# A change to a kernel

A Trainium2 kernel in raw Bass. Each change is traced through the code before it is run; then its result is given, and at the end why.

## The inputs

From the reference program:

~~~python
kernel_name = 'mk_recurrent_d1_jaxref_r2_9564ea'
_drawn_inputs = setup_inputs
def setup_inputs(seed: int=0):
    np.random.seed(seed)
    _w = jnp.asarray
    def _L0_attn_setup():
        import jax, jax.numpy as jnp
        import numpy as np
        D_MODEL = 1024
        N_HEADS = 16
        HEAD_DIM = D_MODEL // N_HEADS
        SCALE = HEAD_DIM ** (-0.5)
        key = jax.random.key(seed)
        ks = jax.random.split(key, 9)
        B, L, D = (4, 2048, D_MODEL)
        s = 1.0 / np.sqrt(D)
        inp = {'x': jax.random.normal(ks[0], (B, L, D), dtype=jnp.float32)}
        inp['Wq'] = jax.random.normal(ks[1], (D, D), dtype=jnp.float32) * s
        inp['bq'] = jnp.zeros((D,), dtype=jnp.float32)
        inp['Wk'] = jax.random.normal(ks[2], (D, D), dtype=jnp.float32) * s
        inp['bk'] = jnp.zeros((D,), dtype=jnp.float32)
        inp['Wv'] = jax.random.normal(ks[3], (D, D), dtype=jnp.float32) * s
        inp['bv'] = jnp.zeros((D,), dtype=jnp.float32)
        inp['Wo'] = jax.random.normal(ks[4], (D, D), dtype=jnp.float32) * s
        inp['bo'] = jnp.zeros((D,), dtype=jnp.float32)
        return inp
    _L0_attn_in = _L0_attn_setup()
    def _L0_ffn_setup():
        import jax, jax.numpy as jnp
        import numpy as np
        E = 8
        K = 2
        CAP = 256
        H = 1024
        F = 4096
        key = jax.random.key(seed)
        ks = jax.random.split(key, 6)
        inp = {'hidden_states': jax.random.normal(ks[0], (2, 512, H), jnp.float32), 'router_w': jax.random.normal(ks[1], (E, H), jnp.float32) * (0.01 / np.sqrt(H)), 'w1': jax.random.normal(ks[2], (F, H), jnp.float32) * (1.0 / np.sqrt(H)), 'b1': jax.random.normal(ks[3], (F,), jnp.float32) * 0.01, 'w2': jax.random.normal(ks[4], (H, F), jnp.float32) * (1.0 / np.sqrt(F)), 'b2': jax.random.normal(ks[5], (H,), jnp.float32) * 0.01}
        return inp
    _L0_ffn_in = _L0_ffn_setup()
    _d = {'L0_attn_x': _L0_attn_in['x'], 'L0_attn_Wq': _L0_attn_in['Wq'], 'L0_attn_bq': _L0_attn_in['bq'], 'L0_attn_Wk': _L0_attn_in['Wk'], 'L0_attn_bk': _L0_attn_in['bk'], 'L0_attn_Wv': _L0_attn_in['Wv'], 'L0_attn_bv': _L0_attn_in['bv'], 'L0_attn_Wo': _L0_attn_in['Wo'], 'L0_attn_bo': _L0_attn_in['bo'], 'L0_ffn_router_w': _L0_ffn_in['router_w'], 'L0_ffn_w1': _L0_ffn_in['w1'], 'L0_ffn_b1': _L0_ffn_in['b1'], 'L0_ffn_w2': _L0_ffn_in['w2'], 'L0_ffn_b2': _L0_ffn_in['b2']}
    _x0 = _d['L0_attn_x']
    _d['L0_attn_x'] = jax.random.normal(jax.random.fold_in(jax.random.key(seed), 1), (4, 1024, 1024), dtype=_x0.dtype)
    del _x0
    return _d
def setup_inputs(seed=0):
    import zlib
    import numpy as np
    out = dict(_drawn_inputs(seed))
    spreads = {'L0_attn_bq': (0.0, 0.432),
     'L0_attn_bk': (0.0, 0.333),
     'L0_attn_bv': (0.0, 0.1),
     'L0_attn_bo': (0.0, 2.0)}
    factors = {'L0_ffn_b1': 8.0, 'L0_ffn_b2': 8.0}
    for name, (base, spread) in spreads.items():
        noise = np.random.default_rng([zlib.crc32(name.encode()), seed]).standard_normal(out[name].shape)
        drawn = base * np.exp(spread * noise) if base else spread * noise
        out[name] = jnp.asarray(drawn.astype(out[name].dtype))
    for name, factor in factors.items():
        out[name] = (out[name] * factor).astype(out[name].dtype)
    return out
~~~

## The kernel

This version passes the check below. Parts that the changes do not touch are left out, as marked.

~~~python
from contextlib import ExitStack
import numpy as np
import concourse.bass as bass
from concourse import mybir
F32 = mybir.dt.float32
F16 = mybir.dt.float16
I32 = mybir.dt.int32
U32 = mybir.dt.uint32
ALU = mybir.AluOpType
ACT = mybir.ActivationFunctionType
AX = mybir.AxisListType
ds = bass.ds
# ... lines 13 to 35 left out
PAIRS = 4
# ... lines 37 to 43 left out
A_OF = {1: "11", 2: "12", 3: "S4", 4: "22", 5: "S1", 6: "S2", 7: "S3"}
B_OF = {1: "11", 2: "21", 3: "22", 4: "T4", 5: "T1", 6: "T2", 7: "T3"}
A_NAMES = ("11", "12", "S2", "S1", "S4", "S3", "22")
# ... lines 47 to 64 left out
def build(nc, x, x_t, w_kv, router, w_up, w_down, b_k, b_v, b_q, b_o, b_1, b_2, out):
# ... lines 66 to 76 left out
    with ExitStack() as ctx:
# ... lines 78 to 95 left out
        acc = arena[:, 0:8192].rearrange("p (t c e) -> p t c e", t=PAIRS, c=4)
# ... lines 97 to 127 left out
        UP_AT = {"11": 0, "12": 1, "22": 2, "S1": 0, "S4": 1, "S2": 2, "S3": 3}
# ... lines 129 to 138 left out
        G_STAGE = {"11": 0, "12": 1, "S4": 1, "22": 2, "21": 3, "S3": 3, "S2": 4, "S1": 5}
# ... lines 140 to 177 left out
        before = xnT_f[:, 13568:13568 + P // 2].bitcast(F16)
# ... lines 179 to 211 left out
        bank = [ctx.enter_context(nc.psum_tensor(f"pair{i}", [P, 2 * BLOCK], F32)) for i in range(4)]
# ... lines 213 to 254 left out
        g_sum, g_hi, g_lo = sem("g_sum"), sem("g_hi"), sem("g_lo")
        down_done, down_added = sem("down_done"), sem("down_added")
# ... lines 257 to 260 left out
        fin_stored = [sem(f"fin_stored{i}") for i in range(PAIRS)]
        block = ctx.enter_context(nc.Block())
        INV_XW = 1.0 / (XS * WS)
        INV_XM = 1.0 / (XS * WM)
        def is_attention(n):
            return n % GROUPS >= FFN_GROUPS
        def attention_quad(k):
            return 4 * (k // (2 * GROUPS)) + k % (2 * GROUPS) - 2 * FFN_GROUPS
        def in_line(k):
            return k % 2 == 1 or k // 2 % GROUPS == 0
        def made(k):
            return ("11", "22", "12", "S2", "S1", "S4", "S3") if in_line(k) else DOWN_A_ORDER
        DOWN_A_ORDER = tuple(DOWN_A)
        def made_count(k, name):
            return 7 * k + made(k).index(name) + 1
        def ended_before(k):
            return k - 1 if k % (2 * GROUPS) and (k % 2 == 0 or k % (2 * GROUPS) == 1) else None
        def f_chunk(k, name):
            w = k // 2 % GROUPS
            w = w if w < FFN_GROUPS else w - FFN_GROUPS
            return 4 * w + 2 * (name[1] == "2") + k % 2
        def slots(k, name):
            at = (k // (2 * GROUPS)) * 2 * BLOCK + (name[0] == "2") * BLOCK
            return slice(at, at + BLOCK)
        def downs_under(n):
            if n % GROUPS == GROUPS - 2:
                return {3: (0,), 4: (1,), 5: (2,), 6: (3,)}
            return {3: (0,), 5: (1,)}
        def downs_in(k):
            if k == 0:
                return 0, (0, 1)
            if k % 2 and k < 2 * GROUPS:
                return (k - 1) // 2, {2 * GROUPS - 1: (4, 5, 6), 2 * GROUPS - 3: ()}.get(k, (2, 3))
            if k == 2 * GROUPS - 2:
                return k // 2 - 1, (2, 3, 4, 5, 6)
            return k // 2 - 1, (4, 5, 6) if 0 < k < 2 * GROUPS else ()
        def behind_adds(k):
            return {2 * FFN_GROUPS: (6,), 2 * GROUPS - 2: (5, 6), 2 * GROUPS - 1: (5, 6)}.get(k, ())
# ... lines 299 to 305 stand in the diff
        def other_bank(k):
            return out_bank(1 - k % 2)
        P7_BANK, P4_BANK = out_bank(2), out_bank(3)
        DOWN_IN_CHAIN = (False, True, True, True, True, False, False)
        def down_banks(j, h):
            return bank[h if DOWN_IN_CHAIN[j] else 2 + h]
        def quad_before(n):
            return 2 * n + (1 if n % GROUPS == GROUPS - 1 else 2)
        def scores(u):
            return bank[2][0:EXPERTS + 1, u * BLOCK:(u + 1) * BLOCK]
        def by_token(u):
            n = (BLOCK // P) * (EXPERTS + 1)
            return bank[0][:, u * BLOCK:u * BLOCK + n].rearrange("p (t e) -> p t e", e=EXPERTS + 1)
        TRANSPOSED, KEPT = (bank[1], bank[3]), (bank[2], bank[3])
        def all_chunks(pair):
            return pair[:, :].rearrange("p (c t) -> p c t", c=CH)
        WKV_BEHIND = ((), (), (0,), (1, 2), (3, 4), (5, 6, 7, 8), (9, 10, 11), (12, 13, 14, 15))
        def read_selected(copy, u, s, pair, at, signal):
            c = slice(4 * (s % 2), 4 * (s % 2) + 4)
            both = bank[pair][:, :].rearrange("p (c w t) -> p c w t", c=4, w=2)
            copy(xT[u][:, s // 2, c, :], both[:, :, 0, :])
            copy(xnT[:, s // 2, c, at], both[:, :, 1, :]).then_inc(signal, 1)
        @block.sync
        def _(sp):
            sp.dma_start(rw_f[:, :, 0:EXPERTS], router).then_inc(router_loaded, 16)
            def load_xt(b, half):
                if b >= 2:
                    sp.wait_ge(scores_done if half else xt_half, b - 1)
                c = slice(CH // 2 * half, CH // 2 * (half + 1))
                sp.dma_start(xt_in[b % 2][:, c, :], x_t[b][:, c, :]).then_inc((xt_late if half else xt_loaded)[b % 2], 16)
            def load_wkv(q):
                if q >= WL:
                    sp.wait_ge(wkv_ready, q - WL + 1)
                sp.dma_start(kv_stage[q], w_kv[q]).then_inc(wkv_loaded[q % WL], 16)
            sp.dma_start(xt_in[0][:, 0:2, :], x_t[0][:, 0:2, :]).then_inc(xt_first, 16)
            sp.dma_start(xt_in[0][:, 2:4, :], x_t[0][:, 2:4, :]).then_inc(xt_loaded[0], 16)
            load_xt(0, 1)
            load_xt(1, 0)
# ... lines 344 to 377 left out
            def load_up_op(a):
# ... lines 379 to 382 left out
                if name[0] == "S":
                    stored(sp, UNITS.index(("up", k, 1)) + 1)
                src = (up_sums if name[0] == "S" else w_up)[k, :, UP_AT[name], :]
                sp.dma_start(up_stage[a % US], src).then_inc(up_loaded[a % US], 16)
            def load_down_op(d):
# ... lines 388 to 391 left out
                if name[0] == "T":
                    stored(sp, UNITS.index(("down", n, 3)) + 1)
# ... lines 394 to 413 left out
            def load_down(n):
                for j in range(7):
                    sp.wait_ge(down_done, 28 * (n - 1) + 4 * j + 4)
# ... lines 417 to 438 left out
            def save_x_sum(i, name):
                sp.wait_ge(xsum_lo, 16)
                sp.dma_start(xop_dram[X_NAMES.index(name)], t_stage[:, i]).then_inc(xsum_saved, 16)
# ... lines 442 to 459 left out
            for n in range(GROUPS - 1):
                for j in range(7):
                    save_up(2 * n + 3, (j,))
                    save_down(n + 1, downs_under(n).get(j, ()))
                if n == 0:
                    sp.wait_ge(down_added, 10)
# ... lines 466 to 469 left out
                elif n < GROUPS - 2:
# ... lines 471 to 478 left out
            for j in range(7):
# ... lines 480 to 486 left out
                for h in (HI, LO):
                    src = (xop_dram[X_NAMES.index(name), :, h] if name[0] == "T"
# ... lines 489 to 494 left out
            load_s(0, range(PAIRS))
            sp.wait_ge(down_added, 14 * (GROUPS - 1))
# ... lines 497 to 503 left out
            for n in range(n0, STEPS):
# ... lines 505 to 511 left out
                else:
                    sp.wait_ge(up_done, 7 * QUADS)
                    sp.wait_ge(s_stored, 128)
                    load_s(1, range(PAIRS))
# ... lines 516 to 518 left out
        def _(pool):
# ... lines 520 to 590 left out
            def save_s(n, sums):
                half = n // GROUPS
                for c, added in sums:
                    pool.wait_ge(down_added, 14 * n + added)
                    tile = HALF_TILES * half + PAIRS * (c // 2)
                    e = slice((c % 2) * BLOCK, (c % 2 + 1) * BLOCK)
                    pool.dma_start(s_dram[tile:tile + PAIRS, :, e].rearrange("t p e -> p t e"), acc[:, :, c, :])\
# ... lines 598 to 603 left out
            for i, n in enumerate((0, 1, 2, 3, 4, 5, 6, 8)):
                if n > FFN_GROUPS - 1:
                    save_s(FFN_GROUPS - 1, FIRST_SUMS + LAST_SUMS)
                for p in range(8):
                    pool.wait_ge(down_done, 28 * n + 4 * min(p, 6) + 4)
# ... lines 609 to 616 left out
            def add_rows(half, i):
                st = HALF_TILES * half + i
                pool.wait_ge(fin_ready, HALF_TILES + LAST_TILES.index(i) + 1 if half else i + 1)
                pool.indirect_dma_start(
                    out, bass.IndirectOffsetOnAxis(ap=meta_s[:, st, 0:1].bitcast(U32), axis=0), fs(i, half), None,
                    bounds_check=TOKENS - 1, oob_is_err=False, compute_op=ALU.add).then_inc(fin_stored[i % PAIRS], 16)
            pool.wait_ge(meta_loaded, 16)
            pool.wait_ge(copied, 16 * 64)
            for i in range(PAIRS):
                add_rows(0, i)
            for i in range(PAIRS, HALF_TILES):
                pool.wait_ge(fin_stored[i - PAIRS], 16)
                pool.dma_start(fs(i, 0), s_dram[i]).then_inc(fs_loaded[i], 16)
            for i in range(PAIRS, HALF_TILES):
# ... lines 631 to 634 left out
            for i in range(PAIRS, HALF_TILES):
# ... lines 636 to 638 left out
            for i in range(PAIRS):
                pool.wait_ge(fin_stored[i], 64)
        @block.scalar
        def _(act):
# ... lines 643 to 735 left out
            def high_down(n, j):
                d = 7 * n + j
                act.wait_ge(down_loaded[d % DS], 16 * (d // DS + 1))
                if n:
                    act.wait_ge(down_done, 28 * (n - 1) + 4 * j + 4)
                    act.wait_ge(down_saved[j], 16 * n)
                elif j == 4:
# ... lines 743 to 749 left out
            def keep_p1(k):
                if k:
                    act.wait_ge(quad_sum, 4 * (k - 1) + 3)
                keep_product(k, 0, copy_a, UP.index(1))
            def keep_p16(k):
                if k:
                    act.wait_ge(quad_sum, 4 * (k - 1) + 2)
                keep_product(k, 1, copy_b, UP.index(6))
            def keep_p165(k):
                act.wait_ge(quad_sum, 4 * k + 1)
                keep_product(k, 2, copy_a, UP.index(5))
            KVQS = [(k, i) for k in range(QUADS) if is_attention(k // 2) for i in range(4)]
            KVQ_HALF = len(KVQS) // HALVES
            def load_kvq(a):
                k, i = KVQS[a]
                if a >= KQ:
                    act.wait_ge(ctx_ready, a - KQ + 1)
                name = VALUES[i]
                act.dma_start(kvq[a % KQ], kvs_dram[f_chunk(k, name), :, slots(k, name)]
                              .rearrange("p (r s) -> p r s", r=2)).then_inc(kvq_loaded[a % KQ], 16)
            def value(k, i):
                name = VALUES[i]
                if name == "21":
                    act.wait_ge(up_done, 7 * k + UP.index(3) + 1)
                    if k:
                        act.wait_ge(g_lo, made_count(k - 1, "S3"))
                    src = chain_bank(k)
                else:
                    act.wait_ge(quad_sum, 4 * k + {"11": 1, "22": 3, "12": 4}[name])
                    src = g_block(name)
                col = f_chunk(k, name)
                if is_attention(k // 2):
                    a = 4 * attention_quad(k) + i
                    to = ("S2", "S1")[i % 2]
                    if i < 2:
                        if k:
                            act.wait_ge(g_lo, made_count(k - 1, to))
                    else:
                        act.wait_ge(phi_ready, a - 1)
                    nc.scalar.activation(g_block(to), src, ACT.Exp, bias=bq_c[:, col:col + 1], scale=INV_XM)
                    nc.scalar.activation(g_block(name), src, ACT.Relu, bias=bq_c[:, col:col + 1], scale=INV_XM)\
                      .then_inc(hidden, 1)
                    ahead = a + KQ - 1
                    if a % KVQ_HALF and ahead // KVQ_HALF == a // KVQ_HALF:
                        load_kvq(ahead)
                else:
                    nc.scalar.activation(g_block(name), src, ACT.Gelu, bias=b1_c[:, col:col + 1], scale=INV_XM)\
                      .then_inc(hidden, 1)
# ... lines 798 to 804 stand in the diff
                    act.wait_ge(hidden, 4 * k + VALUES.index(name) + 1)
                if n:
                    act.wait_ge(down_done, 28 * n if in_line(k) else 28 * (n - 1) + 4 * DOWN_A.index(name) + 4)
                nc.scalar.activation(g_ops[:, A_NAMES.index(name), k % 2, HI, :], g_block(name), ACT.Copy,
                                     scale=CS if is_attention(n) else HS).then_inc(g_hi, 1)
            def gate(half, i):
                act.wait_ge(meta_loaded, 16)
                act.wait_ge(fs_loaded[i], 16 * (half + 1))
                nc.scalar.activation(fs(i, half), fs(i, half), ACT.Silu,
                                     scale=meta_s[:, HALF_TILES * half + i, 1:2].bitcast(F32)).then_inc(gate_ready, 1)
            def gate_weights():
                act.wait_ge(scaled, 1)
                nc.scalar.activation(logits[:, :, :], logits[:, :, :], ACT.Exp)
                nc.scalar.activation(prob[:, :, :], prob[:, :, :], ACT.Exp).then_inc(probs_ready, 1)
            for i in range(16):
                high_x_sum(i)
                if i == 1:
                    gate_weights()
            act.wait_ge(x11_saved, 32)
            for i in range(16, 32):
                if i == 24:
                    act.wait_ge(xraw_saved, 32)
                high_x_sum(i)
                if i >= 20 and i % 2 == 0 and i < 30:
                    high_up(0, (i - 20) // 2)
            act.wait_ge(xsum_done, 32)
            for j in (5, 6):
                high_up(0, j)
            def quad(k):
                half, e = k // (2 * GROUPS), ended_before(k)
                ups = half == 0 and (k == 0 or k % 2 == 1 and k < 2 * GROUPS - 1)
                m, downs = downs_in(k)
                keep_p1(k)
                finishing = k == 2 * GROUPS + 1
                if finishing:
                    for i in range(PAIRS):
                        gate(0, i)
                    keep_p16(k)
                if e is not None:
                    for name in ("S2", "S1", "S4", "S3"):
# ... lines 845 to 869 left out
                    high_up(k + 1, 4)
                if in_line(k):
                    high_g(k, "22")
                for j in set(downs[-2:-1]) - set(behind_adds(k)):
                    high_down(m, j)
                value(k, 2)
                if ups:
                    high_up(k + 1, 5)
                if late:
                    value(k, 3)
                if in_line(k):
                    high_g(k, "12")
                if not late:
                    value(k, 3)
                for j in set(downs[-1:]) - set(behind_adds(k)):
                    high_down(m, j)
                if ups:
                    high_up(k + 1, 6)
                if k == 2 * GROUPS + 2:
                    for i in range(PAIRS, HALF_TILES):
                        gate(0, i)
                if k % (2 * GROUPS) == 2 * FFN_GROUPS - 2:
                    if half == 0:
                        act.wait_ge(sums_stored, 16)
                        act.wait_ge(xsum_done, 24)
                        act.wait_ge(meta_ready, 1)
                    for a in range(KQ):
                        load_kvq(KVQ_HALF * half + a)
            def down(n):
                half = n // GROUPS
                last = n % GROUPS == GROUPS - 1
                k = 2 * n + 2
                ups = half == 0 and not last
                if last:
                    for i in behind_adds(2 * n + 1):
                        high_down(n, i)
                    high_g(2 * n + 1, "S2")
                    for name in ("S1", "S4", "S3"):
# ... lines 908 to 914 stand in the diff
                        high_up(2 * n + 3, j)
                        for i in downs_under(n).get(j, ()):
                            high_down(n + 1, i)
            for half in range(HALVES):
                n0 = half * GROUPS
                quad(2 * n0)
                quad(2 * n0 + 1)
                for n in range(n0, n0 + GROUPS):
                    if n < n0 + GROUPS - 1:
                        quad(2 * n + 2)
                    down(n)
                    if n < n0 + GROUPS - 1:
                        quad(2 * n + 3)
            for i in LAST_TILES:
                gate(1, i)
        @block.vector
        def _(dve):
            scratch = [small[:, 0, n:n + 1] for n in range(TILES)]
            for i, (s, n) in enumerate(((logits_read, 2), (proj_read, 4), (win_stored, 32), (tail_stored, 16),
                         (kv_ready, 2), (stage_dve, 2))):
                nc.vector.memset(scratch[i], 0.0).then_inc(s, n)
            dve.wait_ge(const_ready, 1)
            nc.vector.tensor_copy(iota[:, :], iota_i)
            nc.vector.tensor_copy(ident_f, ident[:, 0:EXPERTS + 1]).then_inc(ident_ready, 1)
            own = Chain(dve, dve_route)
            dve.wait_ge(sums_w_done, 1)
            own.link(nc.vector.tensor_scalar(rw_sum[:, :], bank[3][:, 0:EXPERTS], -1.0 / D, None, ALU.mult))
            def stats_x(u, n, loaded):
                dve.wait_ge(kx_loaded[u], loaded)
                for half in range(2):
                    ins = nc.vector.bn_stats(bn[u][:, half, :], x_in[u][:, half * 512:(half + 1) * 512])
                ins.then_inc(stats_ready, 1)
                dve.wait_ge(stats_ready, n)
                apart(dve)
                nc.vector.bn_aggr(mv[u][:, :], bn[u][:, :, :].rearrange("p a b -> p (a b)")).then_inc(var_ready, 1)
                v, h, a, y = (root[u][:, i:i + 1] for i in range(4))
                dve.wait_ge(var_ready, n)
                apart(dve)
# ... lines 953 to 1180 left out
            def low_down(n, j):
                d = 7 * n + j
                dve.wait_ge(down_hi, d + 1)
                nc.vector.scalar_tensor_tensor(down_ring[:, j, :, LO, :], down_stage[d % DS].rearrange("p (c n) -> p c n", c=2),
                                               WM, down_ring[:, j, :, HI, :], ALU.mult, ALU.subtract).then_inc(down_w[j], 16)
# ... lines 1186 to 1206 left out
            def c11(k):
                dve.wait_ge(up_done, 7 * k + UP.index(2) + 1)
                dve.wait_ge(copy_ready, 3 * k + 1)
                nc.vector.tensor_tensor(in_rows(g_block("11")), copy_a, in_rows(other_bank(k)), ALU.add).then_inc(quad_sum, 1)
            def p167(k):
                dve.wait_ge(up_done, 7 * k + UP.index(7) + 1)
                dve.wait_ge(copy_ready, 3 * k + 2)
                if k:
                    dve.wait_ge(g_lo, made_count(k - 1, "S4"))
                nc.vector.tensor_tensor(in_rows(g_block("12")), copy_b, in_rows(P7_BANK), ALU.add).then_inc(quad_sum, 1)
            def c22(k):
                dve.wait_ge(copy_ready, 3 * k + 3)
                nc.vector.tensor_tensor(in_rows(g_block("22")), copy_a, in_rows(P7_BANK), ALU.add).then_inc(quad_sum, 1)
            def c21(k):
                dve.wait_ge(up_done, 7 * k + UP.index(4) + 1)
                dve.wait_ge(quad_sum, 4 * k + 2)
                nc.vector.tensor_tensor(g_block("12"), g_block("12"), P4_BANK, ALU.add).then_inc(quad_sum, 1)
            def phi(k, i):
                v = g_block(VALUES[i])
                dve.wait_ge(hidden, 4 * k + i + 1)
                nc.vector.scalar_tensor_tensor(v, g_block(("S2", "S1")[i % 2]), 1.0, v, ALU.min, ALU.add).then_inc(phi_ready, 1)
            def times_sums(k, i):
                a = 4 * attention_quad(k) + i
                v = g_block(VALUES[i])
                dve.wait_ge(phi_ready, a + 1)
                dve.wait_ge(kvq_loaded[a % KQ], 16 * (a // KQ + 1))
                nc.vector.scalar_tensor_tensor(in_halves(v), in_halves(v), SCALE, kvq[a % KQ],
                                               ALU.mult, ALU.mult).then_inc(ctx_ready, 1)
            def context(k, i):
                if is_attention(k // 2):
                    phi(k, i)
                    times_sums(k, i)
            def value_ready(k, name):
                i = VALUES.index(name) + 1
                if is_attention(k // 2):
                    dve.wait_ge(ctx_ready, 4 * attention_quad(k) + i)
                else:
                    dve.wait_ge(hidden, 4 * k + i)
            def s3(k):
                value_ready(k, "21")
                nc.vector.tensor_tensor(g_block("S3"), g_block("11"), g_block("21"), ALU.subtract).then_inc(g_sum, 1)
            def s2(k):
                dve.wait_ge(g_sum, 4 * k + 1)
                nc.vector.tensor_tensor(g_block("S2"), g_block("22"), g_block("S3"), ALU.subtract).then_inc(g_sum, 1)
            def s4(k):
                dve.wait_ge(g_sum, 4 * k + 2)
# ... lines 1253 to 1258 stand in the diff
                to = g_ops[:, A_NAMES.index(name), k % 2, :, :]
                nc.vector.scalar_tensor_tensor(to[:, LO, :], g_block(name), CS if is_attention(k // 2) else HS,
                                               to[:, HI, :], ALU.mult, ALU.subtract).then_inc(g_lo, 1)
            def add_down(n, j, h):
                dve.wait_ge(down_done, 28 * n + 4 * j + 2 * h + 2)
                half, w, c = n // GROUPS, n % GROUPS, DOWN_INTO[j]
                to = acc[:, 2 * h:2 * h + 2, c, :]
                src = down_banks(j, h)[:, :].rearrange("p (t e) -> p t e", t=2)
                if w in (0, FFN_GROUPS) and j in (0, 2, 3, 4):
                    if w:
                        dve.wait_ge(s_stored, 64 * half + 64)
                    elif half == 0:
                        dve.wait_ge(xsum_saved, 64)
                    else:
                        dve.wait_ge(fin_ready, PAIRS if c < 2 else HALF_TILES)
                    dve.wait_ge(row_loaded, 32 * half + (32 if w else 16))
                    scale = 1.0 / ((CS if w else HS) * WM)
                    bias = b_row[:, (c % 2) * BLOCK:(c % 2 + 1) * BLOCK].unsqueeze(1).to_broadcast((P, 2, BLOCK))
                    ins = nc.vector.scalar_tensor_tensor(to, src, scale, bias, ALU.mult, ALU.add)
                else:
                    dve.wait_ge(down_added, 14 * n + 2 * j + h - 1)
                    scale = 1.0 / ((CS if is_attention(n) else HS) * WM)
                    ins = nc.vector.scalar_tensor_tensor(to, src, scale, to, ALU.mult, ALU.add)
# ... lines 1282 to 1288 stand in the diff
            def result(half, i, part=None):
                if half:
                    dve.wait_ge(gate_ready, HALF_TILES + LAST_TILES.index(i) + 1)
                    dve.wait_ge(down_added, last_at(4 if i < PAIRS else 5 if part == 1 else 6, i % PAIRS) + 1)
                else:
                    dve.wait_ge(gate_ready, i + 1)
                    dve.wait_ge(down_added, 14 * (GROUPS - 1) + (14 if i >= PAIRS else 10))
                row = acc[:, i % PAIRS, 2 * (i // PAIRS):2 * (i // PAIRS) + 2, :].rearrange("p c e -> p (c e)")
                at = slice(0, D) if part is None else slice(part * BLOCK, (part + 1) * BLOCK)
                ins = nc.vector.tensor_tensor(fs(i, half)[:, at], fs(i, half)[:, at], row[:, at], ALU.mult)
                if part != 1:
                    ins.then_inc(fin_ready, 1)
            def quad(k):
                half, e = k // (2 * GROUPS), ended_before(k)
                ups = half == 0 and (k == 0 or k % 2 == 1 and k < 2 * GROUPS - 1)
                m, downs = downs_in(k)
                last = k % (2 * GROUPS) == 2 * GROUPS - 1
# ... lines 1306 to 1313 stand in the diff
                if e is not None:
                    low_g(e, "S4")
                    low_g(e, "S3")
                if ups:
                    low_up(k + 1, 0)
                context(k, 0)
                if ups:
                    low_up(k + 1, 1)
                p167(k)
                finishing = k == 2 * GROUPS + 1
                if finishing:
                    result(0, 0)
                if ups:
                    low_up(k + 1, 2)
                for j in downs[:-3]:
                    low_down(m, j)
                if in_line(k):
                    low_g(k, "11")
                if ups:
                    low_up(k + 1, 3)
                c22(k)
                if finishing:
                    result(0, 1)
                for j in downs[-3:-2]:
                    low_down(m, j)
                context(k, 1)
                if ups:
                    low_up(k + 1, 4)
                c21(k)
                if finishing:
                    result(0, 2)
                if in_line(k):
                    low_g(k, "22")
                for j in set(downs[-2:-1]) - set(behind_adds(k)):
                    low_down(m, j)
                context(k, 2)
                if ups:
                    low_up(k + 1, 5)
                if not last:
                    context(k, 3)
                if finishing:
                    result(0, 3)
                if in_line(k):
                    low_g(k, "12")
                for j in set(downs[-1:]) - set(behind_adds(k)):
                    low_down(m, j)
                if ups:
                    low_up(k + 1, 6)
            def down(n):
                half = n // GROUPS
                last = n % GROUPS == GROUPS - 1
                k = 2 * n + 2
                ups = half == 0 and not last
                for j in range(7):
                    add_down(n, j, 0)
                    low = {3: (0, 1), 4: (2, 3), 5: (4,), 6: (5,)}.get(j, ()) if n == GROUPS else (j - 1,) if j else ()
# ... lines 1370 to 1382 stand in the diff
                        s2(k)
                    if ups:
                        low_up(2 * n + 3, j)
                        for i in downs_under(n).get(j, ()):
                            low_down(n + 1, i)
                if not last:
                    low_g(k, DOWN_A[6])
# ... lines 1390 to 1436 stand in the diff
                quad(2 * n0 + 1)
                for n in range(n0, n0 + GROUPS):
                    if n < n0 + GROUPS - 1:
                        quad(2 * n + 2)
                        down(n)
                        quad(2 * n + 3)
                    else:
                        last_down(n)
        @block.tensor
        def _(pe):
            mm = nc.tensor.matmul
            pe.wait_ge(const_ready, 1)
            pe.wait_ge(router_loaded, 16)
            for c in range(CH):
                ins = mm(bank[3][:, 0:EXPERTS], ones_f, rw_f[:, c, 0:EXPERTS], start=(c == 0), stop=(c == CH - 1))
            ins.then_inc(sums_w_done, 1)
            pe.wait_ge(ident_ready, 1)
            def scores_by_expert(u, chunks):
                for c in chunks:
                    ins = mm(scores(u), rw_f[:, c, :], xt_in[u][:, c, :], start=(c == 0), stop=(c == CH - 1))
                return ins
            def second_half(u, loaded, chunks):
                pe.wait_ge(xt_late[u], 16 * loaded)
                return scores_by_expert(u, chunks)
            def scores_by_token(u, b):
                pe.wait_ge(scores_read, b + 1)
                pe.wait_ge(logits_read, b + 1)
                for i in range(BLOCK // P):
                    ins = mm(by_token(u)[:, i, :],
                             by_expert[u][0:EXPERTS + 1, i * P:(i + 1) * P], ident_f[0:EXPERTS + 1, :],
                             start=True, stop=True)
                ins.then_inc(logits_done, 1)
            def block_scores(u, b, loaded):
                pe.wait_ge(xt_loaded[u], 16 * loaded)
                scores_by_expert(u, range(CH // 4))
                scores_by_token(1 - u, b - 1)
                scores_by_expert(u, range(CH // 4, CH // 2)).then_inc(xt_half, 1)
            pe.wait_ge(xt_first, 16)
# ... lines 1475 to 1651 left out
            def down_tile(n, j, t, chunks=(0, 1)):
                for c in chunks:
                    for i, (a, b) in enumerate(PASSES):
                        ins = mm(down_banks(j, t // 2)[:, (t % 2) * BLOCK:(t % 2 + 1) * BLOCK],
                                 g_ops[:, A_NAMES.index(DOWN_A[j]), c, a, t * P:(t + 1) * P], down_ring[:, j, c, b, :],
                                 start=(DOWN_STARTS[j] and c == 0 and i == 0), stop=(c == 1 and i == 2),
                                 skip_group_check=True)
                if 1 in chunks:
                    ins.then_inc(down_done, 1)
            def quad_read(n, t):
                k = quad_before(n)
                if t < 2:
                    if t == k % 2:
                        pe.wait_ge(hidden, 4 * k + 4)
                    else:
                        pe.wait_ge(quad_sum, 4 * k + 1)
                else:
                    pe.wait_ge(quad_sum, 4 * k + t + 1)
            def first_chunks(n):
                for j in range(2):
                    pe.wait_ge(down_w[j], 16 * (n + 1))
                    pe.wait_ge(g_lo, made_count(2 * n, DOWN_A[j]))
                    if j == 0:
                        pe.wait_ge(down_added, 14 * n)
                    for t in range(PAIRS):
                        if j:
                            quad_read(n, t)
                        down_tile(n, j, t, (0,))
            def down(n):
                ends = n % GROUPS == GROUPS - 1
                if ends:
                    first_chunks(n)
                for j in range(7):
                    pe.wait_ge(down_w[j], 16 * (n + 1))
                    pe.wait_ge(g_lo, made_count(2 * n + 1, DOWN_A[j]))
                    for t in range(PAIRS):
                        e = 14 * n + 2 * j + t // 2
                        if t % 2 == 0 and j not in (1, 5) and e >= 2:
                            pe.wait_ge(down_added, e - 1)
                        if j == 1 and not ends:
                            quad_read(n, t)
                        down_tile(n, j, t, (1,) if ends and j < 2 else (0, 1))
            def last_down():
                first_chunks(LAST)
                for h in range(2):
                    for j in range(7):
                        pe.wait_ge(down_w[j], 16 * (LAST + 1))
# ... lines 1699 to 1705 stand in the diff
                quad(2 * n0)
                quad(2 * n0 + 1)
                for n in range(n0, n0 + GROUPS):
                    if n < n0 + GROUPS - 1:
                        quad(2 * n + 2)
                    if n < LAST:
                        down(n)
                    else:
                        last_down()
                    if n < n0 + GROUPS - 1:
                        quad(2 * n + 3)
def kernel(L0_attn_x, L0_attn_Wq, L0_attn_bq, L0_attn_Wk, L0_attn_bk, L0_attn_Wv, L0_attn_bv, L0_attn_Wo,
           L0_attn_bo, L0_ffn_router_w, L0_ffn_w1, L0_ffn_b1, L0_ffn_w2, L0_ffn_b2):
    import concourse.bacc as bacc
    from concourse.bass_utils import run_bass_kernel_spmd
    def rows_in(w):
        return np.asarray(w).T.reshape(-1, P, w.shape[0])
    def up_weights(w):
        a = rows_in(w).reshape(2, 4, P, -1, 2, 2, P).transpose(3, 5, 4, 0, 2, 1, 6).reshape(-1, 2, 2, P, BLOCK)
        return np.stack([a[:, 0, 0], a[:, 0, 1], a[:, 1, 1], a[:, 1, 0]], axis=2)
    def down_weights(w):
        b = rows_in(w).reshape(-1, 2, 2, P, 2, BLOCK)
        return np.concatenate([b[:, 0, :, :, 0], b[:, 0, :, :, 1], b[:, 1, :, :, 1], b[:, 1, :, :, 0]], axis=1)\
            .transpose(0, 2, 1, 3)
    def columns(b):
        return np.asarray(b).reshape(-1, P).T
    arrays = {
        "x": np.asarray(L0_attn_x).reshape(TOKENS, D),
        "x_t": np.asarray(L0_attn_x).reshape(TOKEN_BLOCKS, BLOCK, CH, P).transpose(0, 3, 2, 1),
        "w_kv": np.concatenate([rows_in(L0_attn_Wk), rows_in(L0_attn_Wv)]),
        "router": rows_in(L0_ffn_router_w).transpose(1, 0, 2),
        "w_up": np.concatenate([up_weights(L0_ffn_w1), up_weights(L0_attn_Wq)]),
        "w_down": np.concatenate([down_weights(L0_ffn_w2), down_weights(L0_attn_Wo)]),
        "b_k": np.asarray(L0_attn_bk).reshape(1, D), "b_v": np.asarray(L0_attn_bv).reshape(1, D),
        "b_q": columns(L0_attn_bq), "b_o": np.asarray(L0_attn_bo).reshape(1, D),
        "b_1": columns(L0_ffn_b1), "b_2": np.asarray(L0_ffn_b2).reshape(1, D),
    }
    arrays = {n: np.ascontiguousarray(a) for n, a in arrays.items()}
    nc = bacc.Bacc("TRN2", target_bir_lowering=False, num_devices=1)
# ... lines 1745 to 1749 left out
~~~

## The check

Each version is built for the chip and then run in the instruction-level simulator with its race detector on. The run must end, and the outputs must be finite and agree with the reference within bounds. A version can fail by a data race, a semaphore race, a deadlock, NaN or inf, wrong values, a read of memory that it has not written, or a refusal by the build. The simulator fills memory that was never written with NaN and refuses most reads of bytes that still belong to an earlier tile.

## Change 1, to the kernel above

~~~diff
--- before.py
+++ after.py
@@ -299,7 +299,8 @@
         VALUES = ("11", "22", "12", "21")
         LAST = STEPS - 1
         def last_at(j, t):
-            return 14 * LAST + 14 * (t // 2) + 2 * j + t % 2
+            return 14 * LAST + 14 * (t // 2) + 2 * LAST_ADDS.index(j) + t % 2
+        LAST_ADDS = (1, 2, 0, 3, 4, 5, 6)
         LAST_TILES = (0, 1, 4, 5, 2, 3, 6, 7)
         def chain_bank(k):
             return out_bank(k % 2)
@@ -798,7 +799,7 @@
             def high_g(k, name):
                 n = k // 2
                 if name[0] == "S":
-                    act.wait_ge(g_sum, 4 * k + ("S3", "S2", "S4", "S1").index(name) + 1)
+                    act.wait_ge(g_sum, 4 * k + ("S3", "S2", "S1", "S4").index(name) + 1)
                 elif is_attention(n):
                     act.wait_ge(ctx_ready, 4 * attention_quad(k) + VALUES.index(name) + 1)
                 else:
@@ -908,7 +909,7 @@
                         high_g(2 * n + 1, name)
                 for j in range(7):
                     if not last:
-                        for i in behind_adds(k)[j:j + 1]:
+                        for i in behind_adds(k)[j - 2:j - 1] if j >= 2 else ():
                             high_down(n, i)
                         high_g(k, DOWN_A[j])
                     if ups:
@@ -1253,6 +1254,7 @@
                 dve.wait_ge(g_lo, made_count(k, "12"))
                 nc.vector.tensor_tensor(g_block("S4"), g_block("12"), g_block("S2"), ALU.subtract).then_inc(g_sum, 1)
             def s1(k):
+                dve.wait_ge(g_sum, 4 * k + 2)
                 nc.vector.tensor_tensor(g_block("S1"), g_block("S2"), g_block("11"), ALU.add).then_inc(g_sum, 1)
             def low_g(k, name):
                 dve.wait_ge(g_hi, made_count(k, name))
@@ -1282,7 +1284,7 @@
                 ins.then_inc(down_added, 1)
             def last_add(j, t):
                 dve.wait_ge(down_done, 14 * LAST + last_at(j, t) + 1)
-                dve.wait_ge(down_added, last_at(j, t) - 1 if j else 14 * LAST)
+                dve.wait_ge(down_added, last_at(j, t) - 1)
                 to = acc[:, t, DOWN_INTO[j], :]
                 nc.vector.scalar_tensor_tensor(to, down_banks(j, t // 2)[:, (t % 2) * BLOCK:(t % 2 + 1) * BLOCK], 1.0 / (CS * WM),
                                                to, ALU.mult, ALU.add).then_inc(down_added, 1)
@@ -1306,8 +1308,8 @@
                 if e is not None:
                     s3(e)
                     s2(e)
+                    s1(e)
                     s4(e)
-                    s1(e)
                     low_g(e, "S2")
                     low_g(e, "S1")
                 c11(k)
@@ -1370,13 +1372,13 @@
                     for i in () if last else low:
                         low_g(k, DOWN_A[i])
                         if i == 0:
+                            s1(k)
                             s4(k)
-                            s1(k)
                     add_down(n, j, 1)
                     if n == GROUPS and j < 2:
                         for i in range(PAIRS + 2 * j, PAIRS + 2 * j + 2):
                             result(0, i)
-                    for i in behind_adds(k)[j:j + 1]:
+                    for i in behind_adds(k)[j - 2:j - 1] if j >= 2 else ():
                         low_down(n, i)
                     if j == (2 if n == GROUPS else 0) and not last:
                         s3(k)
@@ -1390,47 +1392,51 @@
             def last_down(n):
                 half, e = n // GROUPS, 2 * n + 1
                 phi(e, 3)
-                for at in range(14):
-                    if half:
-                        j, h = at % 7, at // 7
-                        if at == 0:
-                            times_sums(e, 3)
-                            s3(e)
-                        last_add(j, 2 * h)
-                        if at == 0:
-                            s2(e)
-                        if at == 13:
-                            result(half, 6, 0)
-                        last_add(j, 2 * h + 1)
-                        if at == 0:
-                            low_g(e, "S2")
-                        if at == 12:
-                            result(half, 6, 1)
-                            result(half, 7, 1)
-                    else:
-                        j, h = at // 2, at % 2
-                        if at == 0:
-                            times_sums(e, 3)
-                            s3(e)
-                        add_down(n, j, h)
-                        for i in behind_adds(e)[at - 4:at - 3] if at >= 4 else ():
-                            low_down(n, i)
-                    if at == 0:
-                        if not half:
-                            s2(e)
-                    elif at == 1:
-                        if not half:
-                            low_g(e, "S2")
-                        s4(e)
-                        s1(e)
-                        low_g(e, "S1")
-                    elif at < 4:
-                        low_g(e, ("S4", "S3")[at - 2])
-                    if half:
-                        for i in {5: (0,), 8: (1,), 9: (4,), 10: (5,), 11: (2,), 12: (3,), }.get(at, ()):
-                            result(half, i)
-                if half:
-                    result(half, 7, 0)
+                times_sums(e, 3)
+                s3(e)
+                s2(e)
+                if half == 0:
+                    add_down(n, 0, 0)
+                    low_g(e, "S2")
+                    add_down(n, 0, 1)
+                    add_down(n, 1, 0)
+                    s1(e)
+                    add_down(n, 1, 1)
+                    low_g(e, "S1")
+                    s4(e)
+                    for j in range(2, 7):
+                        add_down(n, j, 0)
+                        if j < 4:
+                            low_g(e, ("S4", "S3")[j - 2])
+                            low_down(n, behind_adds(e)[j - 2])
+                        add_down(n, j, 1)
+                    return
+                last_add(1, 0)
+                low_g(e, "S2")
+                last_add(1, 1)
+                s1(e)
+                last_add(2, 0)
+                low_g(e, "S1")
+                last_add(2, 1)
+                last_add(0, 0)
+                last_add(0, 1)
+                s4(e)
+                for j in range(3, 7):
+                    for t in range(2):
+                        last_add(j, t)
+                    if j < 5:
+                        low_g(e, ("S4", "S3")[j - 3])
+                finished = {1: (0,), 2: (1,), 0: (4,), 3: (5,), 4: (2,), 5: (3,)}
+                for j in LAST_ADDS:
+                    for t in range(2, PAIRS):
+                        last_add(j, t)
+                        if j == 6:
+                            result(half, PAIRS + t, 0)
+                    for i in finished.get(j, ()):
+                        result(half, i)
+                    if j == 5:
+                        for i in (6, 7):
+                            result(half, i, 1)
             for half in range(HALVES):
                 n0 = half * GROUPS
                 quad(2 * n0)
@@ -1699,7 +1705,7 @@
                         pe.wait_ge(g_lo, made_count(2 * LAST + 1, DOWN_A[j]))
                         for t in (2 * h, 2 * h + 1):
                             if j in (2, 3, 4, 6):
-                                pe.wait_ge(down_added, last_at(j, t) - 1)
+                                pe.wait_ge(down_added, last_at(j - 1, t) + 1)
                             down_tile(LAST, j, t, (0, 1) if j > 1 else (1,))
             for half in range(HALVES):
                 n0 = half * GROUPS
~~~

### Trace

1. The hunks in order.
 - `last_at` now counts by `LAST_ADDS.index(j)`, order 1, 2, 0, 3, 4, 5, 6. It feeds `down_done` and `down_added` waits.
 - ACT `high_g`: the `g_sum` index swaps S1 and S4.
 - ACT `down`: `high_down` for `behind_adds` moves from j = 0, 1 to j = 2, 3.
 - `s1` gains a wait on `g_sum` 4k+2.
 - `last_add`: the special case for j = 0 in the `down_added` wait goes.
 - DVE `quad` and `down`: `s1` is issued before `s4`, and `low_down` moves to j = 2, 3.
 - DVE `last_down` is rewritten for both halves.
 - PE `last_down`: the `down_added` wait becomes `last_at(j - 1, t) + 1`.

2. Swap of S1 and S4. Does each wait still name the right sum? The increments now come in the order `s3`, `s2`, `s1`, `s4`, giving 4k+1 to 4k+4. `high_g` waits 4k+3 for S1 and 4k+4 for S4, which matches. `s1` reads S2 and 11 and waits 4k+2, so S2 has completed. `s4` writes stage 1, the stage of "12" (`G_STAGE`), and still waits for `g_lo` at `made_count(k, "12")`. `s1` has its own stage 5. ACT's Exp into that stage was read by `phi(k, 3)`, which precedes `s3`. The swap closes.

3. Constants. `f_chunk` and the weight shapes give F = 4096, or 32 column chunks, four per group: FFN_GROUPS = 8. D = 1024 gives 2 more groups, so GROUPS = 10, STEPS = 20, LAST = 19.

4. Moved `high_down`/`low_down`. Could `down_hi`, counted by d, fall out of order?
 - n = 7, k = 16: (7,6) at j = 2, then (8,0) at j = 3 through `downs_under`. In order.
 - n = 8, k = 18: (8,5) at j = 2, and (8,6) at j = 3, before (9,0) at the same j. In order.
 - PE needs `down_w[5]` at j = 5. DVE issues `low_down(8, 5)` after `add_down(8, 2, 1)`, which needs only PE's j = 2. No cycle in the printed lines.
 - n = 9: `low_down` after `add_down(9, 2, 0)` and `add_down(9, 3, 0)`, both before PE's j = 5.
 The loads on SP are left out; the verdict does not rest on them.

5. First half of `last_down`. `down_added` is counted in the order (j, h), and the calls run (0,0), (0,1), (1,0), (1,1), then 2 to 6. That agrees with `add_down`'s wait 14n+2j+h-1. DOWN_A is left out; its only visible constraint is that "12" is entry 0, since in `down` the `s4` right after `low_g(k, DOWN_A[0])` waits for it.

6. Now the final step. PE's loops are unchanged: `for h in range(2)`, `for j in range(7)`, then `for t in (2 * h, 2 * h + 1)`. Each `down_tile` holding chunk 1 increments `down_done`. `first_chunks` runs chunk 0 only and increments nothing. With base 28·19 = 532, the h = 0 increments are:
 - j = 0: t0 → 533, t1 → 534
 - j = 1: t0 → 535, t1 → 536
 - j = 2: t0 → 537, t1 → 538
 - j = 3: t0 → 539

7. `last_add` waits `dve.wait_ge(down_done, 14 * LAST + last_at(j, t) + 1)`. By hand:
 - `last_at(1, 0)` = 266 + 0 + 0 + 0 = 266, so the wait is 266 + 266 + 1 = 533.
 - `last_at(2, 0)` = 268, wait 535.
 - `last_at(0, 0)` = 270, wait 537.
 - `last_at(3, 0)` = 272, wait 539.
 The old formula gave 535 for j = 1 and 537 for j = 2, which are the real counts. The new formula serves the order of DVE's adds, but `down_done` counts PE's products, whose order did not change.

8. Question: does anything else keep `last_add(1, 0)` behind PE's j = 1 tile? Its source is `down_banks(1, 0)` = `bank[0]`, columns 0:512, as `DOWN_IN_CHAIN[1]` is True. The tile j = 0 whose increment satisfies 533 writes `bank[2]`. The second wait is `down_added` ≥ 265, about earlier adds. Before it DVE runs `phi`, `times_sums`, `s3`, `s2`; none waits on PE's j = 1. So DVE may read `bank[0]` while PE accumulates chunk 1 of j = 1 into the same columns.

9. Does timing or another dependency hide it? `last_add(2, 0)` waits 535, the end of tile j = 1, t0, and reads `bank[0]` columns 0:512 again. PE's j = 2 tile writes those columns with six matmuls. PE may start it once `down_added` reaches `last_at(1, 0) + 1` = 267 and its operand is ready. The add of j = 2 follows `last_add(1, 1)` and `s1` with no wait for 537. Nothing orders the read against the six matmuls. The Trainium skill's PSUM page says a TensorE write and a VectorE read of one bank and quadrant at once is a collision error, that the hardware does not arbitrate, and that reads come back wrong.

10. h = 1 repeats it. `last_at(1, 2)` = 280 gives wait 547, which is j = 0, t2; the tile j = 1, t2 ends at 549, and `bank[1]` is read early. The wait for j = 0 (551) is later than needed and harmless; from j = 3 on the counts agree.

11. Might a deadlock come first? PE's j = 2 waits for `last_at(1, t) + 1`, and DVE's `last_add(1, t)` needs only 533 or 534. PE's j = 3 waits for `last_at(2, t) + 1` = 269 at t0, reached by `last_add(2, 0)`. `last_add(0, 0)` needs 537, after PE's j = 2, which is fed by the adds of j = 1. PE's j = 5 overwrites or extends `bank[2]` after j = 4 waited for `last_at(3, t) + 1`, beyond the adds of j = 0. No cycle appears there.

12. Adding up: the swap of sums and the moved weight splits close. The final step has waits two increments short for j = 1 and j = 2 in both halves, leaving DVE reads of `bank[0]` and `bank[1]` unordered with PE's writes. Wrong values would follow, but the race detector should object first, to a PSUM data race.

Verdict before the run: it fails with a data race (chance of passing: 3 in 100).

### Result

The version failed with a data race.

~~~text
PsumBankConflict: PSUM bank conflict (core 0): DVE READ(pair0) and the earlier PE WRITE(pair0) both use PSUM bank 0, partitions 0-31, and nothing orders them: the earlier instruction is PE instruction #9157 and engine DVE is only synchronized with PE instructions through #9151.
Prior Instruction I-18854 :  PE Matmult out=[dt.float32@pair0_set:[[1024, 128], [1, 512]]] in=[dt.float16@arena_set+56320:[[67584, 128], [1, 512]], dt.float16@arena_set+34304:[[67584, 128], [1, 128]]] start_tensor_calc=False stop_tensor_calc=True tile_size=(128, 128) tile_position=(0, 0)  update:S[down_done]++1
Current Instruction I-10080 : DVE TensorScalarPtr wait:S[down_added]>=265 out=[dt.float32@arena_set:[[33792, 128], [1, 512]]] in=[dt.float32@pair0_set:[[1024, 128], [1, 512]], 0.015625, dt.float32@arena_set:[[33792, 128], [1, 512]]] op0=AluOpType.mult reverse0=False op1=AluOpType.add reverse1=False apply_transpose=False is_tensor_scalar_addr=False is_scalar_tensor_tensor=True is_tensor_tensor_scan=False negate_second_output=False  update:S[down_added]++1
~~~

## Trying a fix

Steps 7 and 8 found this: `S[down_added]>=265` marks `last_add(1, 0)`, reading `pair0`. Its wait for 533 covers PE through #9151. Matmul #9157, two three-matmul tiles later, closes j = 1, t0 and brings 535. The `down_done` target must keep PE's product order.

~~~diff
--- before.py
+++ after.py
@@ -1284,5 +1284,5 @@
                 ins.then_inc(down_added, 1)
             def last_add(j, t):
-                dve.wait_ge(down_done, 14 * LAST + last_at(j, t) + 1)
+                dve.wait_ge(down_done, 28 * LAST + 14 * (t // 2) + 2 * j + t % 2 + 1)
                 dve.wait_ge(down_added, last_at(j, t) - 1)
                 to = acc[:, t, DOWN_INTO[j], :]
~~~

Every final add now waits for its own tile: 535 for (1, 0), 537 for (2, 0), 533 for (0, 0), and likewise in the second pass. `last_at` still counts adds for `down_added`, as PE and `result` need. The longer waits could close a cycle if `DOWN_A[2]` were S1, since `low_g(e, "S1")` follows `last_add(2, 0)`. That table is left out; S2 is likely there, so a pass is expected. Chance of passing: 88 in 100.

The patched version passed the check.

The run confirms that waiting for PE's own count removes the race, and that the doubt about `DOWN_A[2]`, a left-out line, brought no deadlock; the version was not run on a chip. The longer waits would also close a cycle if `DOWN_A[1]` were S2, since `low_g(e, "S2")` follows `last_add(1, 0)`; the pass rules that out too. The patch cures the fault and keeps the whole change. For j = 1 and 2 the add now waits for its own product; for j = 0 the target falls by four counts, so no order is added there. No other printed wait needs mending.

## Why change 1 failed

The deciding rule comes from the code: a wait must count the increments in the order in which their engine makes them. Before the change `last_at` counted j in the order 0 to 6, which was both PE's order and DVE's, so one helper served both semaphores.

The fault would matter on a chip. DVE could add an unfinished product, and the Trainium skill's PSUM page says that a TensorE write with a VectorE read of one bank and quadrant raises an error and mostly returns wrong data.

The trace in hindsight. Step 7 decided it, on the PE counts of step 6, and step 8 placed the read in `bank[0]`. The early read at j = 2 (wait 535, real end 537) and those of the second pass over the tiles (547 against 549) were not reached by the failing run. The patched version has neither. Its pass settles, for the simulator, the doubts about the S1/S4 swap, the moved weight splits and a deadlock. Step 4 left SP's loads aside as not printed, and step 5 inferred DOWN_A's first entry from the wait in `s4`. Step 5 was wrong to call that the only visible constraint. In the first half `add_down(n, 1, 0)` precedes `low_g(e, "S1")`, so `DOWN_A[1]` cannot be S1. In the final step `last_add(3, 0)` waits for PE's j = 3 before `low_g(e, "S4")`, so `DOWN_A[3]` cannot be S4. Step 11 did not weigh these waits on `g_lo`.

To carry over. When a consumer's order of work changes and one index helper feeds waits on two semaphores, recompute each wait against the engine that increments that semaphore. Here only `down_added` follows the new order; `down_done` keeps PE's.
